# A change to a kernel

A Trainium2 kernel in raw Bass. Each change is traced through the code before it is run; then its result is given, and at the end why.

## The inputs

From the reference program:

~~~python
kernel_name = 'mk_metaformer_d2_conv_nhwc256_r4_c0e1d2'
~~~

The reference program's inputs, by name, type and shape:

~~~text
x: float32 [32, 16, 16, 64]
L0_conv_w1: float32 [3, 3, 64, 64]
L0_conv_b1: float32 [64]
L0_conv_w2: float32 [3, 3, 64, 64]
L0_conv_b2: float32 [64]
L0_ffn_router_w: float32 [8, 64]
L0_ffn_w1: float32 [8, 64, 64]
L0_ffn_b1: float32 [8, 64]
L0_ffn_w2: float32 [8, 64, 64]
L0_ffn_b2: float32 [8, 64]
L1_conv_Wd: float32 [8, 64, 64]
L1_conv_Wc: float32 [64, 512]
L1_conv_bc: float32 [64]
L1_ffn_Wr: float32 [64, 8]
L1_ffn_br: float32 [8]
L1_ffn_W1: float32 [8, 64, 64]
L1_ffn_b1: float32 [8, 64]
L1_ffn_g1: float32 [8, 64]
L1_ffn_be1: float32 [8, 64]
L1_ffn_m1: float32 [8, 64]
L1_ffn_v1: float32 [8, 64]
L1_ffn_W2: float32 [8, 64, 64]
L1_ffn_b2: float32 [8, 64]
L1_ffn_g2: float32 [8, 64]
L1_ffn_be2: float32 [8, 64]
L1_ffn_m2: float32 [8, 64]
L1_ffn_v2: float32 [8, 64]
L1_ffn_Wo: float32 [8, 64, 64]
L1_ffn_bo: float32 [8, 64]
~~~

## The kernel

This version passes the check below. Parts that the changes do not touch are left out, as marked.

~~~python
from contextlib import ExitStack
import concourse.bass as bass
from concourse import mybir
ALU = mybir.AluOpType
ACT = mybir.ActivationFunctionType
AX = mybir.AxisListType
F32 = mybir.dt.float32
F32R = mybir.dt.float32r
P = 128
B, H, W, C = 32, 16, 16, 64
E = 8
T = 4
NP = B // 2
KP = E // 2
CH = P * T
NB = NP // 2
T2 = 2 * T
NG = 4
GP = NP // NG
M = H * W
PADH, PADW = H + 2, W + 2
EPS_C, EPS_T, EPS_BN = 1e-6, 1e-5, 1e-3
ROUNDS = 3
DIRECTIONS = [(0, -1), (1, -1), (1, 0), (1, 1), (0, 1), (-1, 1), (-1, 0), (-1, -1)]
VECS = ["L1_ffn_b1", "L1_ffn_g1", "L1_ffn_be1", "L1_ffn_m1", "L1_ffn_v1",
        "L1_ffn_b2", "L1_ffn_g2", "L1_ffn_be2", "L1_ffn_m2", "L1_ffn_v2"]
ROW = {name: KP * n for n, name in enumerate(VECS)}
ROW_GB1 = KP * len(VECS)
ROW_GB2 = ROW_GB1 + 1
ROW_BC = ROW_GB1 + 2
ROW_ROUTER = ROW_GB1 + 4
ROW_B1 = ROW_ROUTER + E
NROWS = ROW_B1 + E
def wait(eng, sem, value):
    if isinstance(value, int) and value <= 0:
        return
    eng.wait_ge(sem, value)
def rep(ap, axis, n):
    shape = list(ap.shape)
    shape[axis] = n
    return ap.broadcast_to(shape)
def metaformer_kernel(nc, a, out):
    ctx = ExitStack()
    with ctx:
        def sb(name, shape, dt=F32):
            return ctx.enter_context(nc.sbuf_tensor(name, shape, dt))
        sems = {}
        def sem(name):
            sems[name] = ctx.enter_context(nc.semaphore(name))
            return sems[name]
        pair = [ctx.enter_context(nc.psum_tensor(f"pair{i}", [P, 2, 512], F32)) for i in range(4)]
        bank = [pair[i // 2][:, i % 2, :] for i in range(8)]
        x = sb("x", [P, NP, T * C])
        xn = sb("xn", [P, NP, T * C])
# ... lines 55 to 57 left out
        hid1, hid2 = hid[:, 0], hid[:, 1]
        spread = [xs_ffn[:, :, :].rearrange("p e n -> p (e n)").rearrange("p (e i n) -> p e i n", e=E, i=2),
                  hid[:, :, :, :, :].rearrange("p a b c n -> p (a b c n)").rearrange("p (e i n) -> p e i n", e=E, i=2)]
        ident = sb("ident", [P, P])
# ... lines 62 to 111 left out
        YZ = sb("YZ", [P, NP, 2, C])
# ... lines 113 to 124 left out
        xs = sb("xs", [P, 3, CH])
        scaled = sb("scaled", [P, 2, 2, 2, 2 * P])
        yTs = sb("yTs", [P, CH])
        yTf = sb("yTf", [P, 2, 2 * P])
# ... lines 129 to 131 left out
        both = sb("both", [P, T2 * E])
        cw = sb("cw", [P, T2 * E])
        cT = sb("cT", [T2 * E, 2, P])
        c_dram = nc.dram_tensor("c_dram", [NB, 2, E, CH], F32)
# ... lines 136 to 156 left out
        S = sem
# ... lines 158 to 218 left out
        tok_T = S("tok_T")
        tok_T_copied = S("tok_T_copied")
        logits_done = S("logits_done")
        route_step = S("route_step")
# ... lines 223 to 228 left out
        hidden_done = S("hidden_done")
        hidden_gelu = S("hidden_gelu")
        hidden_scaled = S("hidden_scaled")
        second_done = S("second_done")
        moe_y_copied = S("moe_y_copied")
# ... lines 234 to 271 left out
        def blk(t, b):
            return t[:, bass.ds(2 * b, 2), :].rearrange("p i (t c) -> p (i t) c", c=C)
        STEPS = 2 * ROUNDS
        def ns_group(n):
            return 2 * (n // STEPS) + n % 2
        def ns_last(n):
            return n % STEPS >= STEPS - 2
        def z_moves(n):
            return sum(not ns_last(m) for m in range(n))
        GRAM_BANK, Y0_BANK = (0, 1, 6, 6), (2, 3, 6, 6)
        HP = NP // 2
        COL_ZU, COL_W, COL_C1, COL_C2 = 0, 2 * NP, 4 * NP, 6 * NP
        COL_VECS = 8 * NP
        def halves(j):
            return slice(C * j, C * (j + 1))
        def on_diag(t, gr, j):
            return t[halves(j), GP * gr:GP * (gr + 1), halves(j)]
        block = ctx.enter_context(nc.Block())
        @block.sync
        def _(sp):
            for half in range(2):
                first = slice(GP // 2 * half, GP // 2 * (half + 1))
                sp.dma_start(x[:, first, :], x_dram[:, first, :]).then_inc(x_first[half], 16)
            for g in range(1, NG):
                sp.dma_start(x[:, GP * g:GP * (g + 1), :], x_dram[:, GP * g:GP * (g + 1), :]).then_inc(x_in[g], 16)
            sp.dma_start(gw1[:, :], a["L0_conv_w1"][1, 1]).then_inc(w_gate, 16)
            sp.dma_start(gw2[:, :], a["L0_conv_w2"][1, 1]).then_inc(w_gate, 16)
            sp.wait_ge(zeroed, 2)
            for name in VECS:
                sp.dma_start(vec_rows[ROW[name]:ROW[name] + KP, :],
                             a[name].rearrange("(k two) h -> k (two h)", two=2)).then_inc(w_vec, 16)
            for half in range(2):
                s = slice(C * half, C * (half + 1))
                sp.dma_start(vec_rows[ROW_GB1:ROW_GB1 + 1, s], a["L0_conv_b1"].rearrange("(a c) -> a c", a=1)).then_inc(w_vec, 16)
                sp.dma_start(vec_rows[ROW_GB2:ROW_GB2 + 1, s], a["L0_conv_b2"].rearrange("(a c) -> a c", a=1)).then_inc(w_vec, 16)
                sp.dma_start(vec_rows[ROW_ROUTER:ROW_B1, s], a["L0_ffn_router_w"]).then_inc(w_vec, 16)
                sp.dma_start(vec_rows[ROW_B1:NROWS, s], a["L0_ffn_b1"]).then_inc(w_vec, 16)
                sp.dma_start(vec_rows[ROW_BC:ROW_BC + 1, s], a["L1_conv_bc"].rearrange("(a c) -> a c", a=1)).then_inc(w_vec, 16)
            for half in range(2):
                s = slice(C * half, C * (half + 1))
                sp.dma_start(w1f[s, :].rearrange("p (e h) -> p e h", e=E), a["L0_ffn_w1"].rearrange("e c h -> c e h")).then_inc(w_moe, 16)
                sp.dma_start(w2[s, :, :], a["L0_ffn_w2"].rearrange("e h c -> h e c")).then_inc(w_moe, 16)
                sp.dma_start(wd[s, :, :], a["L1_conv_Wd"].rearrange("(k two) c e -> two c k e", two=2)[half]).then_inc(w_conv, 16)
            for th in range(2):
                for it in range(T):
                    first = T * E * th + it
                    sp.dma_start(b2m[first:first + T * (E - 1) + 1:T, T * th + it, :], a["L0_ffn_b2"]).then_inc(w_moe, 16)
            sp.dma_start(wc[:, :, :], a["L1_conv_Wc"].rearrange("o (d e) -> o d e", d=8)).then_inc(w_conv, 16)
            for half in range(2):
                s = slice(C * half, C * (half + 1))
                sp.dma_start(f1f[s, :].rearrange("p (e h) -> p e h", e=E), a["L1_ffn_W1"].rearrange("e c h -> c e h")).then_inc(w_ffn, 16)
                sp.dma_start(f2[s, :, :], a["L1_ffn_W2"].rearrange("(k two) h o -> two h k o", two=2)[half]).then_inc(w_ffn, 16)
                sp.dma_start(fo[s, :, :], a["L1_ffn_Wo"].rearrange("(k two) h c -> two h k c", two=2)[half]).then_inc(w_ffn, 16)
                sp.dma_start(fo2[s, :, :], a["L1_ffn_Wo"].rearrange("e h c -> h e c")).then_inc(w_ffn, 16)
            for part in range(2):
                sp.dma_start(bo[E * part:E * (part + 1), :], a["L1_ffn_bo"]).then_inc(w_ffn, 16)
            sp.dma_start(wr[:, :], a["L1_ffn_Wr"]).then_inc(w_ffn, 16)
            sp.dma_start(br[:, :], rep(a["L1_ffn_br"].rearrange("(a e) -> a e", a=1), 0, P)).then_inc(w_ffn, 16)
            for b in range(NB):
                sp.wait_ge(c_copied, b + 1)
                sp.dma_start(c_dram.ap()[b].rearrange("h e (r n) -> (h e r) n", r=T), cT[:, b % 2, :]).then_inc(c_written, 16)
                sp.wait_ge(c_written, 16 * (b + 1))
                for k in range(KP):
                    wait(sp, hidden_scaled, KP * (b - 2) + k + 1)
                    wait(sp, c_spread[k], 32 * b)
                    for th in range(2):
                        sp.dma_start(spread[b % 2][halves(th), 2 * k:2 * k + 2, :, :].rearrange("p e i n -> p (e i n)"),
                                     rep(c_dram.ap()[b, th, 2 * k:2 * k + 2].rearrange("(a e) n -> a (e n)", a=1), 0, C)).then_inc(c_spread[k], 16)
            for b in range(NB):
                sp.wait_ge(ffn_added, b + 1)
                sp.dma_start(o_dram[:, 2 * b:2 * b + 2, :], x[:, 2 * b:2 * b + 2, :]).then_inc(stored, 16)
            sp.wait_ge(stored, 16 * NB)
        R_U16, R_FEAT, R_FEATT, R_LOG, R_MAX, R_SUB, R_SUM, R_REC, R_W, R_WH, R_WL, R_CTAB = range(1, 13)
        W_GATE, W_VEC, W_MOE, W_CONV, W_FFN = 32, 16 * (len(VECS) + 10), 16 * 12, 48, 16 * 12
        def pair_of(product, n):
            if product == "layer1":
                at = 2 * n - 1 + max(0, (n - 3) // 4) if n else 0
            elif product == "layer2":
                at = 2 * n + 2 + max(0, (n - 2) // 4)
            else:
                at = 9 * n + 13
            return pair[(3, 1, 0)[at % 3]]
        @block.gpsimd
        def _(pool):
            g = nc.gpsimd
            g.memset(neg_half[:, :], -0.5).then_inc(consts, 1)
            g.memset(pos_half[:, :], 0.5).then_inc(consts, 1)
            g.memset(eps_vec[:, 0:T2], EPS_C).then_inc(consts, 1)
            g.memset(eps_vec[:, T2:2 * T2], EPS_T).then_inc(consts, 1)
            g.memset(vec_rows[:, :], 0.0).then_inc(zeroed, 1)
            g.memset(b2m[:, :, :], 0.0).then_inc(zeroed, 1)
            g.memset(ident[:, :], 0.0).then_inc(consts, 1)
            g.memset(two_ident15[:, :], 0.0).then_inc(consts, 1)
            g.memset(two_ident[:, :], 0.0).then_inc(consts, 1)
            g.memset(half_mean[:, :], 0.0).then_inc(consts, 1)
            g.memset(sel_f[:, :, :], 0.0).then_inc(consts, 1)
            g.memset(same_img[:, :], 0.0).then_inc(consts, 1)
            for e in range(E):
                g.memset(rank[:, :].rearrange("p (h e r) -> p h e r", h=2, e=E)[:, :, e, :], float(E - e)).then_inc(consts, 1)
            pool.wait_ge(consts, 18)
            g.memset(same_img[0:C, 0:C], 1.0).then_inc(consts, 1)
            pool.wait_ge(consts, 19)
            g.memset(same_img[C:P, C:P], 1.0).then_inc(consts, 1)
            pool.wait_ge(consts, 20)
            def fill(tile, value, base, pattern):
                return g.affine_select(out=tile, in_=tile, compare_op=ALU.not_equal, fill=value, base=base,
                                       pattern=pattern, channel_multiplier=1)
            fill(ident[:, :], 1.0, 0, [[-1, P]]).then_inc(consts, 1)
            n = 21
            for tile, value, step in ((two_ident, 1.0, (0, -C)), (two_ident15, 1.5, (0, -C)), (half_mean, 1.0 / B, (0, -C, C))):
                for base in step:
                    pool.wait_ge(consts, n)
                    fill(tile[:, :], value, base, [[-1, tile.shape[1]]]).then_inc(consts, 1)
                    n += 1
            for base in (0, -E):
                pool.wait_ge(consts, n)
                fill(sel_f[:, :, :].rearrange("p k (u h) -> p k u h", u=2), 1.0, base, [[-2, KP], [-1, 2], [0, C]]).then_inc(consts, 1)
                n += 1
            pool.wait_ge(zeroed, 2)
            def tok_rstd(gr):
                pool.wait_ge(tok_mean_var, gr + 1)
                wait(pool, tok_rstd_ready, gr)
                g.tensor_scalar(veps[:, :], mv2[:, gr % 2, :, 1], EPS_C, None, ALU.add).then_inc(tok_var_eps, 1)
                pool.wait_ge(tok_var_eps, gr + 1)
                wait(pool, tok_normed, gr)
                g.tensor_tensor(rstd[:, :], veps[:, :], neg_half[:, :], ALU.pow).then_inc(tok_rstd_ready, 1)
            def centre_rows(gr):
                pool.wait_ge(row_mean, gr + 1)
                wait(pool, rows_T, 2 * (gr - 1))
                wait(pool, row_squares, GP * (gr - 1))
                g.tensor_tensor(xcc[gr % 2][:, :, :], xn[:, GP * gr:GP * (gr + 1), :],
                                rep(rmean[:, gr % 2, :].rearrange("p (n o) -> p n o", o=1), 2, M), ALU.subtract).then_inc(rows_centred, 1)
# ... lines 404 to 437 left out
            def moe_x1(b):
                if b >= NB:
                    return
                pool.wait_ge(gate_ready, 1 if b < NB // 2 else 2)
                gx = blk(xn, b).rearrange("p (i t) c -> p i t c", t=T)
                gb = rep(gate[:, 2 * b:2 * b + 2, :].rearrange("p i (o c) -> p i o c", o=1), 2, T)
                g.tensor_tensor(gx, gx, gb, ALU.mult).then_inc(gated, 1)
                pool.wait_ge(gated, b)
                g.tensor_tensor(blk(x, b), blk(x, b), blk(xn, b), ALU.add).then_inc(x1_ready, 1)
            def moe_rstd(b):
                if b >= NB:
                    return
                pool.wait_ge(moe_mean_var, b + 1)
                wait(pool, moe_rstd_ready, b)
                g.tensor_scalar(veps[:, 0:T2], mv[:, 0:T2, 1], EPS_T, None, ALU.add).then_inc(moe_var_eps, 1)
                pool.wait_ge(moe_var_eps, b + 1)
                wait(pool, moe_normed, b)
                g.tensor_tensor(rstd[:, 0:T2], veps[:, 0:T2], neg_half[:, 0:T2], ALU.pow).then_inc(moe_rstd_ready, 1)
            def moe_sub(b):
                if b >= NB:
                    return
                pool.wait_ge(moe_normed, b)
                g.tensor_tensor(xc[:, :, :], blk(x, b), rep(mv[:, 0:T2, 0].rearrange("p (n o) -> p n o", o=1), 2, C),
                                ALU.subtract).then_inc(moe_centred, 1)
# ... lines 462 to 470 left out
            def moe_resid(b):
                if b >= NB:
                    return
                pool.wait_ge(moe_normed, b + 1)
                xb = blk(x, b).rearrange("p (i t) c -> p t i c", i=2)
                g.tensor_tensor(xb, xb, xnb[:, b % 2].rearrange("p (t i) c -> p t i c", i=2), ALU.add).then_inc(moe_residual, 1)
# ... lines 477 to 497 left out
            def ln_scale(st, b):
                pool.wait_ge(ln_var_ready[st], b + 1)
                wait(pool, ln_normed[st], b - 1)
                g.tensor_tensor(ln_rstd[:, st, b % 2, :], ln_var[:, st, b % 2, :], neg_half[:, 0:T2], ALU.pow).then_inc(ln_rstd_ready[st], 1)
# ... lines 502 to 527 left out
        def _(dve):
            v = nc.vector
            def over(col, n, c=C):
                return rep(col.rearrange("p (n o) -> p n o", o=1), 2, c)
# ... lines 532 to 548 left out
            def tok_sub(gr):
                xg = x[:, GP * gr:GP * (gr + 1), :].rearrange("p i (t c) -> p (i t) c", c=C)
                ng = xn[:, GP * gr:GP * (gr + 1), :].rearrange("p i (t c) -> p (i t) c", c=C)
                dve.wait_ge(tok_mean_var, gr + 1)
                v.tensor_tensor(ng, xg, over(mv2[:, gr % 2, :, 0], 16), ALU.subtract).then_inc(tok_centred, 1)
# ... lines 554 to 578 left out
            def diagonals(n):
                gr = ns_group(n)
                dve.wait_ge(ns_YZ_copied, n + 1)
                for j in range(2):
                    last = v.tensor_copy(on_diag(Zd, gr, j), YZ[halves(j), GP * gr:GP * (gr + 1), 1, :])
                last.then_inc(ns_Z_on_diag, 1)
            def row_sums(gr):
                gs = slice(GP * gr, GP * (gr + 1))
                dve.wait_ge(ns_YZ_copied, STEPS * (gr // 2) + STEPS - 1 + gr % 2)
                v.tensor_reduce(u_sum[:, gs], YZ[:, gs, 0, :], AX.X, ALU.add).then_inc(u_summed, 1)
                dve.wait_ge(u_summed, gr + 1)
                own = rep(same_img[:, 0:P:C].rearrange("p (o n) -> p o n", o=1), 1, GP)
                v.tensor_tensor(u_own[:, gs, :], over(u_sum[:, gs], GP, 2), own, ALU.mult).then_inc(u_split, 1)
            def moe_stat(b, t):
                if b >= NB:
                    return
                if t == 0:
                    wait(dve, x1_ready, b)
                    wait(dve, moe_mean_var, b)
                v.bn_stats(stats[:, t, :], blk(x, b)[:, t, :]).then_inc(moe_slot_stats, 1)
            def moe_aggr(b):
                dve.wait_ge(moe_slot_stats, T2 * (b + 1))
                wait(dve, moe_var_eps, b)
                wait(dve, moe_centred, b)
                for t in range(T2):
                    last = v.bn_aggr(mv[:, t, :], stats[:, t, :])
                last.then_inc(moe_mean_var, 1)
            def moe_stats(b):
                for t in range(T2):
                    moe_stat(b, t)
                moe_aggr(b)
            def moe_sub(b):
                dve.wait_ge(moe_mean_var, b + 1)
                wait(dve, moe_normed, b)
                v.tensor_tensor(xc[:, :, :], blk(x, b), over(mv[:, 0:T2, 0], T2), ALU.subtract).then_inc(moe_centred, 1)
            def moe_mult(b):
                u = b % 2
                dve.wait_ge(moe_rstd_ready, b + 1)
                dve.wait_ge(moe_centred, b + 1)
                wait(dve, moe_residual, b - 1)
                wait(dve, tok_T, b - 1)
                v.tensor_tensor(xnb[:, u].rearrange("p (t i) c -> p t i c", i=2), xc[:, :, :].rearrange("p (i t) c -> p t i c", i=2),
                                rep(rstd[:, 0:T2].rearrange("p (i t o) -> p t i o", i=2, o=1), 3, C), ALU.mult).then_inc(moe_normed, 1)
            ROUTE = 16
            def route(b, part, ahead=NB):
                base = ROUTE * b
                lg = bank[7][:, 0:T2 * E]
                mx = lambda i: m12[:, i, :]
                by_e = lambda flat: flat.rearrange("p (h e r) -> p h r e", h=2, e=E)
                bc = lambda col: rep(col.rearrange("p (h r o) -> p h r o", h=2, o=1), 3, E)
                TT = v.tensor_tensor
                def step(n, after):
                    dve.wait_ge(route_step, base + after)
                if part == 0:
                    dve.wait_ge(logits_done, b + 1)
                    v.tensor_reduce(mx(0), by_e(lg), AX.X, ALU.max).then_inc(route_step, 1)
                    moe_stat(ahead, 0)
                    step(2, 1)
                    TT(by_e(raw1), by_e(lg), bc(mx(0)), ALU.is_equal).then_inc(route_step, 1)
                    moe_stat(ahead, 1)
                    step(3, 2)
                    TT(raw1, raw1, rank[:, :], ALU.mult).then_inc(route_step, 1)
                    moe_stat(ahead, 2)
                    step(4, 3)
                    v.tensor_reduce(mx(2), by_e(raw1), AX.X, ALU.max).then_inc(route_step, 1)
                    moe_stat(ahead, 3)
                    step(5, 4)
                    TT(by_e(one1[:, :]), by_e(raw1), bc(mx(2)), ALU.is_equal).then_inc(route_step, 1)
                    moe_stat(ahead, 4)
                    step(6, 5)
                    v.scalar_tensor_tensor(out=tmp, in0=one1[:, :], scalar=-3.0e38, in1=lg, op0=ALU.mult, op1=ALU.add).then_inc(route_step, 1)
                    moe_stat(ahead, 5)
                    step(7, 6)
                    v.tensor_reduce(mx(1), by_e(tmp), AX.X, ALU.max).then_inc(route_step, 1)
                    step(8, 7)
                    wait(dve, route_tanh, b)
                    TT(mx(4), mx(1), mx(0), ALU.subtract).then_inc(route_step, 1)
                    TT(by_e(one2), by_e(tmp), bc(mx(1)), ALU.is_equal).then_inc(route_step, 1)
                if part == 1:
                    step(10, 9)
                    TT(one2, one2, rank[:, :], ALU.mult).then_inc(route_step, 1)
                    moe_stat(ahead, 6)
                    step(11, 10)
                    v.tensor_reduce(mx(3), by_e(one2), AX.X, ALU.max).then_inc(route_step, 1)
                    moe_stat(ahead, 7)
                    step(12, 11)
                    TT(by_e(one2), by_e(one2), bc(mx(3)), ALU.is_equal).then_inc(route_step, 1)
                    step(13, 12)
                    TT(diff, one2, one1[:, :], ALU.subtract).then_inc(route_step, 1)
                    TT(both[:, :], one1[:, :], one2, ALU.add).then_inc(route_step, 1)
                if part == 2:
                    dve.wait_ge(route_tanh, b + 1)
                    step(15, 14)
                    TT(by_e(diff), by_e(diff), bc(mx(5)), ALU.mult).then_inc(route_step, 1)
                    step(16, 15)
                    wait(dve, c_T, b)
                    TT(cw[:, :], diff, both[:, :], ALU.add).then_inc(route_step, 1)
            def moe_add(b):
                dve.wait_ge(moe_y_back, b + 1)
                dve.wait_ge(moe_residual, b + 1)
                xb = x[:, 2 * b:2 * b + 2, :].rearrange("p i n -> p (i n)")
                v.tensor_tensor(xb, xb, bank[7 if b == NB - 1 else 6], ALU.add).then_inc(moe_added, 1)
            def moe_scale(b, k):
                N = KP * b + k
                dve.wait_ge(c_spread[k], 32 * (b + 1))
                dve.wait_ge(hidden_gelu, 2 * N + 2)
                wait(dve, second_done, N - 1)
                v.tensor_tensor(scaled[:, N % 2].rearrange("p u i n -> p i u n"),
                                pair[N % 2][:, :, :].rearrange("p i (u n) -> p i u n", u=2),
                                spread[b % 2][:, 2 * k:2 * k + 2, :, :].rearrange("p u i n -> p i u n"), ALU.mult).then_inc(hidden_scaled, 1)
            def ln_start(st, b):
                if st:
                    dve.wait_ge(mix_added, b + 1)
                else:
                    dve.wait_ge(moe_added, b + 1)
                v.tensor_reduce(ln_sum[:, st, b % 2, :], blk(x, b), AX.X, ALU.add).then_inc(ln_summed[st], 1)
                dve.wait_ge(ln_summed[st], b + 1)
                wait(dve, ln_squared[st], b - 1)
                wait(dve, ln_normed[st], b - 1)
                v.scalar_tensor_tensor(out=ln_c[:, st, b % 2], in0=over(ln_sum[:, st, b % 2, :], T2), scalar=-1.0 / C, in1=blk(x, b),
                                       op0=ALU.mult, op1=ALU.add).then_inc(ln_centred[st], 1)
            def ln_vars(st, b):
                dve.wait_ge(ln_squared[st], b + 1)
                dve.wait_ge(ln_eps, st + 1)
                wait(dve, ln_rstd_ready[st], b - 1)
                v.tensor_reduce(ln_var[:, st, b % 2, :], ln_sq[st], AX.X, ALU.add).then_inc(ln_var_ready[st], 1)
            def ln_mult(st, b):
                dve.wait_ge(ln_rstd_ready[st], b + 1)
                wait(dve, ffn_T if st else mix_T, b - 1)
                xc_ = ln_c[:, st, b % 2].rearrange("p (i t) c -> p t i c", i=2)
                rs_ = rep(ln_rstd[:, st, b % 2, :].rearrange("p (i t o) -> p t i o", i=2, o=1), 3, C)
                v.tensor_tensor(ln_x[:, st, b % 2].rearrange("p (t i) c -> p t i c", i=2), xc_, rs_,
                                ALU.mult).then_inc(ln_last_normed if st else ln_normed[0], 1)
            def mix_add(b):
                dve.wait_ge(mix_back_done, b + 1)
                xb = x[:, 2 * b:2 * b + 2, :].rearrange("p i n -> p (i n)")
                v.tensor_tensor(xb, xb, bank[7], ALU.add).then_inc(mix_added, 1)
            def ns_t(n):
                gr = ns_group(n)
                dve.wait_ge(ns_ZY, n + 1)
                for j in range(2):
                    p = bank[gr % 2][halves(j), 0:GP * C].rearrange("p (i c) -> p i c", c=C)
                    i15 = rep(two_ident15[halves(j), :].rearrange("p (o n) -> p o n", o=1), 1, GP)
                    last = v.scalar_tensor_tensor(out=on_diag(Td, gr, j), in0=p, scalar=-0.5, in1=i15, op0=ALU.mult, op1=ALU.add)
                last.then_inc(ns_T_ready, 1)
            def y_terms(h):
                hs = slice(HP * h, HP * (h + 1))
                dve.wait_ge(u_summed, 2 * h + 2)
                for j in range(2):
                    v.tensor_scalar(yv[:, 1, hs, j], u_sum[halves(j), hs], 1.5 / C, None, ALU.mult).then_inc(y_terms_ready, 1)
                dve.wait_ge(root_trace, 1)
                for j in range(2):
                    v.tensor_copy(yv[:, 0, hs, j], root[halves(j), hs]).then_inc(y_terms_ready, 1)
            def z_columns(h):
                hs = slice(HP * h, HP * (h + 1))
                dve.wait_ge(zu_done, h + 1)
                for j in range(2):
                    c0 = COL_ZU + 2 * HP * h + j
                    v.tensor_copy(z_own[halves(j), hs, j], bank[4][0:C, c0:c0 + 2 * HP - 1:2]).then_inc(zu_split, 1)
            def y_final(h):
                cs_ = slice(2 * HP * h, 2 * HP * (h + 1))
                yf = yv[:, :, :, :].rearrange("p k i j -> p k (i j)")
                dve.wait_ge(yzu_done, h + 1)
                dve.wait_ge(y_terms_ready, 4 * h + 4)
                v.scalar_tensor_tensor(out=yf[:, 2, cs_], in0=bank[4][0:C, COL_W + 2 * HP * h:COL_W + 2 * HP * (h + 1)],
                                       scalar=-0.5 / C, in1=yf[:, 1, cs_], op0=ALU.mult, op1=ALU.add).then_inc(y_ready, 1)
                dve.wait_ge(y_ready, 2 * h + 1)
                v.tensor_tensor(yf[:, 3, cs_], yf[:, 2, cs_], yf[:, 0, cs_], ALU.mult).then_inc(y_ready, 1)
            def gate_rows(h):
                hs = slice(HP * h, HP * (h + 1))
                dve.wait_ge(conv2_tanh, h + 1)
                for j in range(2):
                    v.tensor_scalar(gsig[halves(j), hs], g2[:, hs, j], 0.5, 0.5, ALU.mult, ALU.add).then_inc(gate_rows_ready, 1)
                dve.wait_ge(gate_rows_ready, 3 * h + 2)
                v.tensor_tensor(gspread[:, hs, :], over(gsig[:, hs], HP), rep(two_ident[:, :].rearrange("p (o c) -> p o c", o=1), 1, HP),
                                ALU.mult).then_inc(gate_rows_ready, 1)
# ... lines 755 to 888 left out
            def rstep(n, ins):
                ins.then_inc(rt_vector, 1)
# ... lines 891 to 913 left out
            def spread_in(k):
                dve.wait_ge(rt_spread, k + 1)
                v.tensor_copy(wspread[:, k].rearrange("p u t n -> p (u t n)"), bank[4][:, :]).then_inc(rt_copied_vector, 1)
# ... lines 917 to 929 left out
            def ffn_add(b):
                dve.wait_ge(ffn_y_back, b + 1)
                dve.wait_ge(const_added, b + 1)
                xb = x[:, 2 * b:2 * b + 2, :].rearrange("p i n -> p (i n)")
                v.tensor_tensor(xb, xb, pair_of("back", b)[:, 0, :], ALU.add).then_inc(ffn_added, 1)
# ... lines 935 to 946 left out
        def _(act_e):
            s = nc.scalar
            def z_diagonals(gr):
                act_e.wait_ge(Z0_ready, gr + 1)
                act_e.wait_ge(diag_zero, 1)
                for j in range(2):
                    last = s.activation(on_diag(Zd, gr, j), YZ[halves(j), GP * gr:GP * (gr + 1), 1, :], ACT.Copy)
                last.then_inc(Z0_on_diag, 1)
            def first_y(gr):
                act_e.wait_ge(Y0_done, gr + 1)
                s.activation(YZ[:, GP * gr:GP * (gr + 1), 0, :], bank[Y0_BANK[gr]][:, 0:GP * C].rearrange("p (i c) -> p i c", c=C),
                             ACT.Copy).then_inc(Y0_copied, 1)
# ... lines 959 to 969 left out
            def ns_copy(n):
                gr = ns_group(n)
                act_e.wait_ge(ns_TYTZ, n + 1)
                s.activation(YZ[:, GP * gr:GP * (gr + 1), :, :].rearrange("p i s c -> p (i s c)"), bank[2 + gr % 2][:, :],
                             ACT.Copy).then_inc(ns_YZ_copied, 1)
            def gate_relu(h):
                cs_ = slice(2 * HP * h, 2 * HP * (h + 1))
                act_e.wait_ge(conv1_done, h + 1)
                s.activation(g1[:, cs_], bank[4][0:C, COL_C1 + 2 * HP * h:COL_C1 + 2 * HP * (h + 1)], ACT.Relu,
                             bias=cols[0:C, ROW_GB1:ROW_GB1 + 1]).then_inc(conv1_relu, 1)
            def gate_tanh(h):
                cs_ = slice(2 * HP * h, 2 * HP * (h + 1))
                act_e.wait_ge(conv2_done, h + 1)
                act_e.wait_ge(cols_ready, 2)
                s.activation(g2[:, :, :].rearrange("p i j -> p (i j)")[:, cs_], bank[4][0:C, COL_C2 + 2 * HP * h:COL_C2 + 2 * HP * (h + 1)],
                             ACT.Tanh, scale=0.5, bias=half_gb2[:, 0:1]).then_inc(conv2_tanh, 1)
            def gate_out(h):
                act_e.wait_ge(gate_in_psum, h + 1)
                s.activation(gate[:, HP * h:HP * (h + 1), :].rearrange("p i c -> p (i c)"), bank[5][:, :], ACT.Copy).then_inc(gate_ready, 1)
# ... lines 989 to 1024 left out
            ns_copy(11)
            def evac_x(b):
                act_e.wait_ge(tok_T, b + 1)
                wait(act_e, hidden_done, KP * (b - 2))
                s.activation(xs[:, b % 3, :], bank[6], ACT.Copy).then_inc(tok_T_copied, 1)
            def tanh(b):
                act_e.wait_ge(route_step, 16 * b + 8)
                wait(act_e, route_step, 16 * (b - 1) + 15)
                s.activation(m12[:, 5, :], m12[:, 4, :], ACT.Tanh, scale=0.5).then_inc(route_tanh, 1)
            def c_copy(b):
                act_e.wait_ge(c_T, b + 1)
                wait(act_e, c_written, 16 * (b - 1))
                wait(act_e, second_done, KP * (b - 2) + 1)
                s.activation(cT[:, b % 2, :], bank[7][0:T2 * E, P:2 * P], ACT.Copy, scale=0.5).then_inc(c_copied, 1)
            def evac_y(b):
                act_e.wait_ge(second_done, KP * (b + 1))
                wait(act_e, moe_y_back, b)
                s.activation(yTs[:, :].rearrange("p (h n) -> p h n", h=2), pair[2][:, :, 0:2 * P], ACT.Copy).then_inc(moe_y_copied, 1)
            def gelu(b, k):
                N = KP * b + k
                act_e.wait_ge(hidden_done, N + 1)
                for u in range(2):
                    h = pair[N % 2][:, :, 2 * P * u:2 * P * (u + 1)]
                    e = ROW_B1 + 2 * k + u
                    s.activation(h, h, ACT.Gelu, bias=cols[:, e:e + 1]).then_inc(hidden_gelu, 1)
            def ln_square(st, b):
                act_e.wait_ge(ln_centred[st], b + 1)
                wait(act_e, ln_var_ready[st], b)
                s.activation(ln_sq[st][:, :, 0:C], ln_c[:, st, b % 2], ACT.Square, scale=0.125).then_inc(ln_squared[st], 1)
            def mix_pad(b):
                act_e.wait_ge(mix_T, b + 1)
                wait(act_e, conv_done, b - 1)
                src = bank[6][:, :].rearrange("p (t i r w) -> p i r w t", t=T, i=2, r=H)
                for j in range(2):
                    dst = xp[:, b % 2, 1:H + 1, j, 1:W + 1].rearrange("p r (w t) -> p r w t", t=T)
                    last = s.activation(dst, src[:, j], ACT.Copy)
                last.then_inc(mix_padded, 1)
            def mix_bias(b):
                act_e.wait_ge(conv_done, b + 1)
                wait(act_e, mix_back_done, b - 1)
                for i in range(2):
                    src = pair[2 * (b % 2)][:, i, 0:2 * P].rearrange("p (r j q u) -> p u j r q", r=H, j=2, u=2)
                    for u in range(2):
                        last = s.activation(cvs[:, b % 2, i, u, :].rearrange("p (j r q) -> p j r q", j=2, r=H), src[:, u], ACT.Identity,
                                            bias=cols[:, ROW_BC:ROW_BC + 1])
                last.then_inc(conv_copied, 1)
            def ffn_in(b):
                act_e.wait_ge(ffn_T, b + 1)
                s.activation(xs_ffn[:, b, :], bank[2 + b % 2][:, :], ACT.Copy).then_inc(ffn_T_copied, 1)
            act_e.wait_ge(conv_v, 1)
            s.activation(vconv[:, :, :], bank[7][:, :].rearrange("p (d o) -> p d o", d=8), ACT.Copy).then_inc(conv_vs, 1)
            gate_relu(1)
            gate_tanh(1)
            evac_x(0)
            evac_x(1)
            gate_out(1)
            tanh(0)
            c_copy(0)
            for b in range(NB):
                gelu(b, 0)
                if b == 0:
                    tanh(1)
                if b + 2 < NB:
                    evac_x(b + 2)
                if b == NB - 1:
                    ln_square(0, 0)
                gelu(b, 1)
                if b:
                    evac_y(b - 1)
                if b + 1 < NB:
                    c_copy(b + 1)
                gelu(b, 2)
                if b == NB - 1:
                    ln_square(0, 1)
                gelu(b, 3)
                if b + 2 < NB:
                    tanh(b + 2)
            act_e.wait_ge(consts_v, 1)
            mix_pad(0)
            evac_y(NB - 1)
            ln_square(0, 2)
            for b in range(NB + 3):
                if b + 1 < NB:
                    mix_pad(b + 1)
                if b + 3 < NB:
                    ln_square(0, b + 3)
                if b < NB:
                    mix_bias(b)
                if 1 <= b < NB + 1:
                    ln_square(1, b - 1)
                if b == NB - 1:
                    s.activation(fm[:, 3, :], neg_half[:, 0:T], ACT.Exp).then_inc(rt_exp_table, 1)
                if b >= 3:
                    ffn_in(b - 3)
            def first_relu(n):
                k = n % KP
                act_e.wait_ge(layer1_done, n + 1)
                wait(act_e, layer2_done, n - 1)
                s.activation(hid1[:, n % 2, :, :], pair_of("layer1", n)[:, :, :], ACT.Relu, scale=bn1[:, 0, k:k + 1],
                             bias=bn1[:, 1, k:k + 1]).then_inc(layer1_relu, 1)
            def evac_f(b):
                act_e.wait_ge(layer3_done, KP * (b + 1))
                wait(act_e, ffn_y_back, b)
                s.activation(yTf[:, :, :], pair[2][:, :, 0:2 * P], ACT.Copy).then_inc(ffn_y_copied, 1)
            act_e.wait_ge(bn_step, 11)
            first_relu(0)
            act_e.wait_ge(rt_vector, R_SUB)
            s.activation(fl[:, 2], fl[:, 1], ACT.Exp).then_inc(rt_scalar, 1)
            first_relu(1)
            act_e.wait_ge(rt_tensor, 4)
            s.activation(wT[:, :], bank[1][0:2 * E, :], ACT.Copy).then_inc(rt_scalar, 1)
            for i in range(2):
                act_e.wait_ge(rt_spread, 2 * i + 2)
                s.activation(wspread[:, 2 * i + 1].rearrange("p u t n -> p (u t n)"), bank[5][:, :], ACT.Copy).then_inc(rt_copied_scalar, 1)
            for n in range(2, KP * NB):
                first_relu(n)
                if n > KP and n % KP == 1:
                    evac_f(n // KP - 1)
            evac_f(NB - 1)
        @block.tensor
        def _(pe):
            t = nc.tensor
            def rows_out(gr):
                pe.wait_ge(rows_centred, gr + 1)
                wait(pe, rows_T_copied, 2 * gr)
                for c in range(2):
                    for i in range(GP):
                        last = t.transpose(bank[4 + c][:, P * i:P * (i + 1)], xcc[gr % 2][:, i, P * c:P * (c + 1)], ident[:, :])
                    last.then_inc(rows_T, 1)
                pe.wait_ge(row_squares, GP * (gr + 1))
                wait(pe, trace_read, 2 * gr)
                t.matmul(bank[7][:, GP * gr:GP * (gr + 1)], same_img[:, :], sumsq[:, GP * gr:GP * (gr + 1)],
                         start=True, stop=True).then_inc(trace_done, 1)
            def gram(gr):
# ... lines 1159 to 1166 left out
            def first_product(gr):
                pe.wait_ge(Z0_on_diag, gr + 1)
                for i in range(GP):
                    k = GP * gr + i
                    last = t.matmul(bank[Y0_BANK[gr]][:, C * i:C * (i + 1)], Zd[:, k, :], Ac[:, k, :], start=True, stop=True)
                last.then_inc(Y0_done, 1)
# ... lines 1173 to 1192 left out
            def z_times_u(h):
                for i in range(HP * h, HP * (h + 1)):
                    pe.wait_ge(u_split, i // GP + 1)
                    last = t.matmul(bank[4][0:C, COL_ZU + 2 * i:COL_ZU + 2 * i + 2], YZ[:, i, 1, :], u_own[:, i, :], start=True, stop=True)
                last.then_inc(zu_done, 1)
            def y_times_zu(h):
                pe.wait_ge(zu_split, 2 * h + 2)
                for i in range(HP * h, HP * (h + 1)):
                    last = t.matmul(bank[4][0:C, COL_W + 2 * i:COL_W + 2 * i + 2], YZ[:, i, 0, :], z_own[:, i, :], start=True, stop=True)
                last.then_inc(yzu_done, 1)
            def gate_conv1(h):
                pe.wait_ge(y_ready, 2 * h + 2)
                pe.wait_ge(w_gate, W_GATE)
                t.matmul(bank[4][0:C, COL_C1 + 2 * HP * h:COL_C1 + 2 * HP * (h + 1)], gw1[:, :],
                         yv[:, 3, HP * h:HP * (h + 1), :].rearrange("p i j -> p (i j)"), start=True, stop=True).then_inc(conv1_done, 1)
            def gate_conv2(h):
                cs_ = slice(2 * HP * h, 2 * HP * (h + 1))
                pe.wait_ge(conv1_relu, h + 1)
                t.matmul(bank[4][0:C, COL_C2 + 2 * HP * h:COL_C2 + 2 * HP * (h + 1)], gw2[:, :], g1[:, cs_],
                         start=True, stop=True).then_inc(conv2_done, 1)
            def gate_spread(h):
                pe.wait_ge(gate_rows_ready, 3 * h + 3)
                wait(pe, gate_ready, h)
                t.matmul(bank[5][:, :], same_img[:, :], gspread[:, HP * h:HP * (h + 1), :].rearrange("p i c -> p (i c)"),
                         start=True, stop=True).then_inc(gate_in_psum, 1)
# ... lines 1218 to 1239 left out
            t.transpose(bank[4][:, COL_VECS:COL_VECS + NROWS], vec_rows[:, :], ident[0:NROWS, 0:NROWS]).then_inc(vecs_ready, 1)
            prod_p(4)
            prod_p(5)
            first_product(3)
            prod_yz(4)
            prod_yz(5)
            prod_p(6)
            prod_p(7)
            prod_yz(6)
            pe.wait_ge(cols_ready, 1)
            z_times_u(0)
            pe.wait_ge(w_conv, W_CONV)
            pe.wait_ge(trace_all, 1)
            for k in range(4):
                t.transpose(bank[6][0:C, P * k:P * (k + 1)], wd[:, k, :], ident[:, :])
            for d in range(8):
                last = t.transpose(bank[7][0:C, C * d:C * (d + 1)], wc[:, d, :], ident[0:C, 0:C])
            last.then_inc(conv_wT, 1)
            prod_yz(7)
            y_times_zu(0)
            prod_p(8)
            gate_conv1(0)
            prod_p(9)
            gate_conv2(0)
            prod_yz(8)
            prod_yz(9)
            gate_spread(0)
            prod_p(10)
            prod_p(11)
            prod_yz(10)
            prod_yz(11)
            pe.wait_ge(bn_step, 10)
            pe.wait_ge(conv_wTs, 3)
            for k in range(KP):
                last = t.transpose(bank[6][:, P * k:P * (k + 1)], rep(bn2[:, 0, k:k + 1], 1, P), ident[:, :])
            last.then_inc(s2_spread, 1)
            for d in range(8):
                last = t.matmul(bank[7][:, C * d:C * (d + 1)],
                                wdT[:, d, :, :].rearrange("p o c -> p (o c)"),
                                wcT[:, d, :], start=True, stop=True)
            last.then_inc(conv_v, 1)
            z_times_u(1)
            y_times_zu(1)
            def moe_x(b):
                pe.wait_ge(moe_normed, b + 1)
                wait(pe, tok_T_copied, b)
                wait(pe, moe_added, b - 3)
                for j in range(T):
                    last = t.transpose(bank[6][:, P * j:P * (j + 1)], xnb[:, b % 2, 2 * j:2 * j + 2, :].rearrange("p i c -> p (i c)"), ident[:, :])
                last.then_inc(tok_T, 1)
            def moe_logits(b):
                pe.wait_ge(tok_T_copied, b + 1)
                wait(pe, c_copied, b)
                o = bank[7][:, 0:T2 * E].rearrange("p (h e i u) -> p h u i e", h=2, e=E, i=2)
                for j in range(T):
                    last = t.matmul(o[:, j // 2, j % 2], xs[:, b % 3, P * j:P * (j + 1)], router[:, :, :], start=True, stop=True)
                last.then_inc(logits_done, 1)
            def moe_c(b):
                pe.wait_ge(route_step, 16 * (b + 1))
                t.transpose(bank[7][0:T2 * E, P:2 * P], cw[:, :], ident[:, :]).then_inc(c_T, 1)
            def moe_first(b, k):
                N = KP * b + k
                wait(pe, hidden_scaled, N - 1)
                if k == 0:
                    pe.wait_ge(tok_T_copied, b + 1)
                for u in range(2):
                    e = 2 * k + u
                    for i in range(2):
                        for th in range(2):
                            last = t.matmul(pair[N % 2][halves(th), i, 2 * P * u:2 * P * (u + 1)], w1f[halves(i), C * e:C * (e + 1)],
                                            xs[halves(i), b % 3, 2 * P * th:2 * P * (th + 1)], start=True, stop=True)
                last.then_inc(hidden_done, 1)
            def moe_bias(b):
                wait(pe, moe_y_copied, b)
                pe.wait_ge(c_copied, b + 1)
                for th in (1, 0):
                    for u in range(2):
                        for i in range(2):
                            last = t.matmul(pair[2][halves(i), th, P * u:P * (u + 1)], b2m[:, 4 * th + 2 * i + u, :], cT[:, b % 2, :],
                                            start=(u == 0), stop=False)
                    if th:
                        last.then_inc(bias_in, 1)
            def moe_second(b, k):
                N = KP * b + k
                if k == 0:
                    moe_bias(b)
                pe.wait_ge(hidden_scaled, N + 1)
                for u in range(2):
                    for th in range(2):
                        if k == 0 and u == 0 and th:
                            pe.wait_ge(bias_in, b + 1)
                        for i in range(2):
                            last = t.matmul(pair[2][halves(i), th, 0:2 * P], w2[halves(th), 2 * k + u, :], scaled[halves(th), N % 2, u, i, :],
                                            start=False, stop=(k == KP - 1 and u == 1))
                last.then_inc(second_done, 1)
            def moe_back(b):
                pe.wait_ge(moe_y_copied, b + 1)
                wait(pe, tok_T_copied, min(b + 3, NB))
                if b == NB - 1:
                    pe.wait_ge(c_copied, NB)
                o = bank[7 if b == NB - 1 else 6].rearrange("p (i t c) -> p t i c", i=2, t=T)
                for j in range(T):
                    last = t.transpose(o[:, j], yTs[:, P * j:P * (j + 1)], ident[:, :])
                last.then_inc(moe_y_back, 1)
            def mix_x(b):
                pe.wait_ge(ln_normed[0], b + 1)
                wait(pe, mix_padded, b)
                if b == 0:
                    pe.wait_ge(moe_added, NB - 1)
                for j in range(T):
                    last = t.transpose(bank[6][:, P * j:P * (j + 1)], ln_x[:, 0, b % 2, 2 * j:2 * j + 2, :].rearrange("p i c -> p (i c)"), ident[:, :])
                last.then_inc(mix_T, 1)
            def ffn_x(b):
                if b < NB - 1:
                    pe.wait_ge(ln_normed[1], b + 1)
                else:
                    pe.wait_ge(ln_last_normed, 1)
                wait(pe, ffn_T_copied, b - 1)
                o = bank[2 + b % 2].rearrange("p (j t n) -> p t j n", j=2, t=T)
                for j in range(T):
                    last = t.transpose(o[:, j], ln_x[:, 1, b % 2, 2 * j:2 * j + 2, :].rearrange("p i c -> p (i c)"), ident[:, :])
                last.then_inc(ffn_T, 1)
            def mix_conv(b):
                pe.wait_ge(mix_padded, b + 1)
                wait(pe, conv_copied, b - 1)
                if b == 1:
                    pe.wait_ge(moe_added, NB)
                rows = [xp[halves(i), b % 2].rearrange("p r j w -> p (r j) w") for i in range(2)]
                for d, (dx, dy) in enumerate(DIRECTIONS):
                    for i in range(2):
                        src = rows[i][:, 2 * (1 - dy):2 * (1 - dy + H), 1 - dx:1 - dx + W].rearrange("p a (q h u) -> p h a q u", h=2, u=2)
                        for half in range(2):
                            last = t.matmul(pair[2 * (b % 2)][halves(half), i, 0:2 * P], vconv[halves(i), d, :], src[:, half],
                                            start=(d == 0), stop=(d == 7))
                last.then_inc(conv_done, 1)
            def mix_back(b):
                pe.wait_ge(conv_copied, b + 1)
                wait(pe, mix_added, b)
                o = bank[7].rearrange("p (i h u c) -> p i u h c", i=2, h=2, u=2)
                for i in range(2):
                    for u in range(2):
                        last = t.transpose(o[:, i, u], cvs[:, b % 2, i, u, :], ident[:, :])
                last.then_inc(mix_back_done, 1)
            gate_conv1(1)
            pe.wait_ge(f2_scaled, 2)
            moe_x(0)
            gate_conv2(1)
            pe.wait_ge(conv_vs, 1)
            pe.wait_ge(router_ready, 2)
            moe_logits(0)
            moe_x(1)
            gate_spread(1)
            pe.wait_ge(w_moe, W_MOE)
            pe.wait_ge(ns_YZ_copied, 2 * STEPS)
            moe_first(0, 0)
            moe_first(0, 1)
            pe.wait_ge(gate_ready, 2)
            pe.wait_ge(conv2_tanh, 2)
            moe_c(0)
            moe_logits(1)
            for b in range(NB):
                if b:
                    moe_first(b, 0)
                    moe_second(b - 1, 2)
                if b + 2 < NB:
                    moe_x(b + 2)
                if b:
                    moe_first(b, 1)
                    moe_second(b - 1, 3)
                if b + 1 < NB:
                    moe_c(b + 1)
                moe_first(b, 2)
                moe_second(b, 0)
                if b:
                    moe_back(b - 1)
                if b + 2 < NB:
                    moe_logits(b + 2)
                moe_first(b, 3)
                moe_second(b, 1)
            mix_x(0)
            moe_second(NB - 1, 2)
            moe_second(NB - 1, 3)
            moe_back(NB - 1)
            pe.wait_ge(hidden_gelu, 8 * NB)
            pe.wait_ge(hidden_scaled, KP * NB)
            for b in range(NB + 1):
                if b + 1 < NB:
                    mix_x(b + 1)
                if b < NB:
                    mix_conv(b)
                if b >= 1:
                    mix_back(b - 1)
                if b >= 3:
                    ffn_x(b - 3)
            pe.wait_ge(b2_sel, 4)
            for k in range(KP):
                last = t.matmul(bank[4][0:2 * E, 0:C], b2sel[:, k, :, :].rearrange("p s e -> p (s e)"), fo[:, k, :],
                                start=(k == 0), stop=(k == KP - 1))
            last.then_inc(rt_tensor, 1)
            def ffn1(n):
                b, k = n // KP, n % KP
                if k == 0:
                    pe.wait_ge(ffn_T_copied, b + 1)
                if n > KP and k == 0:
                    pe.wait_ge(ffn_added, b - 1)
                elif n > KP and k == 3:
                    pe.wait_ge(layer1_relu, n)
                else:
                    wait(pe, layer2_scaled, 2 * (n - 2))
                for r in range(2):
                    for u in range(2):
                        e = 2 * k + u
                        last = t.matmul(pair_of("layer1", n)[halves(u), r, :], f1f[halves(r), C * e:C * (e + 1)], xs_ffn[halves(r), b, :],
                                        start=True, stop=True)
                last.then_inc(layer1_done, 1)
            def ffn2(n):
                k = n % KP
                pe.wait_ge(layer1_relu, n + 1)
                if n > KP and k == 2:
                    pe.wait_ge(layer2_scaled, 2 * n)
                for u in range(2):
                    for r in range(2):
                        last = t.matmul(pair_of("layer2", n)[halves(r), u, :], f2[halves(u), k, :], hid1[halves(u), n % 2, r, :],
                                        start=True, stop=True)
                last.then_inc(layer2_done, 1)
            def ffn3(n):
                b, k = n // KP, n % KP
                if k == 0:
                    wait(pe, ffn_y_copied, b)
                pe.wait_ge(layer2_scaled, 2 * n + 2)
                for u in range(2):
                    for r in range(2):
                        for half in range(2):
                            last = t.matmul(pair[2][halves(half), r, 0:2 * P], fo2[halves(r), 2 * k + u, :],
                                            hid2[halves(r), n % 2, u, :].rearrange("p (j h u n) -> p h u j n", j=2, h=2, u=2)[:, half],
                                            start=(k == 0 and u == 0), stop=(k == KP - 1 and u == 1))
                last.then_inc(layer3_done, 1)
            def ffn_back(b):
                pe.wait_ge(ffn_y_copied, b + 1)
                pe.wait_ge(layer2_scaled, 2 * min(KP * b + KP + 1, KP * NB))
                o = pair_of("back", b)[:, 0, :].rearrange("p (r h j c) -> p r j h c", r=2, h=2, j=2)
                for r in range(2):
                    for j in range(2):
                        last = t.transpose(o[:, r, j], yTf[:, r, P * j:P * (j + 1)], ident[:, :])
                last.then_inc(ffn_y_back, 1)
            pe.wait_ge(batch_sum, NB - 2)
            for q in range(2):
# ... lines 1487 to 1514 left out
            def weights_out(k):
                for u in range(2):
                    one = rep(sel[0:2 * E, k, C * u:C * u + 1], 1, P)
                    last = t.matmul(bank[4 + k % 2][:, 2 * P * u:2 * P * (u + 1)], one, wT[:, :].rearrange("p (t n) -> p t n", t=T)[:, :, 0:C],
                                    start=True, stop=True)
                last.then_inc(rt_spread, 1)
# ... lines 1521 to 1545 left out
_INS = ['x', 'L0_conv_w1', 'L0_conv_b1', 'L0_conv_w2', 'L0_conv_b2', 'L0_ffn_router_w', 'L0_ffn_w1', 'L0_ffn_b1',
# ... lines 1547 to 1549 left out
_OUTS = [((32, 16, 16, 64), 'float32')]
def kernel(**inputs):
# ... lines 1552 to 1557 left out
    for name in _INS:
        arr = _np.ascontiguousarray(inputs[name])
        arrays[f"in_{name}_dram"] = arr
        args[name] = nc.dram_tensor(f"in_{name}_dram", arr.shape, _mybir.dt.from_np(arr.dtype), kind="ExternalInput").ap()
    outs = []
    for i, (shape, dtype) in enumerate(_OUTS):
        dt = _mybir.dt.from_np(_np.dtype(dtype))
        outs.append(nc.dram_tensor(f"out_{i}_dram", shape, dt, kind="ExternalOutput").ap())
# ... lines 1566 to 1570 left out
~~~

## The check

Each version is built for the chip and then run in the instruction-level simulator with its race detector on. The run must end, and the outputs must be finite and agree with the reference within bounds. A version can fail by a data race, a semaphore race, a deadlock, NaN or inf, wrong values, a read of memory that it has not written, or a refusal by the build. The simulator fills memory that was never written with NaN and refuses most reads of bytes that still belong to an earlier tile.

## Change 1, to the kernel above

~~~diff
--- before.py
+++ after.py
@@ -332,7 +332,7 @@
                 sp.dma_start(c_dram.ap()[b].rearrange("h e (r n) -> (h e r) n", r=T), cT[:, b % 2, :]).then_inc(c_written, 16)
                 sp.wait_ge(c_written, 16 * (b + 1))
                 for k in range(KP):
-                    wait(sp, hidden_scaled, KP * (b - 2) + k + 1)
+                    wait(sp, hidden_scaled, 2 * (KP * (b - 2) + k + 1))
                     wait(sp, c_spread[k], 32 * b)
                     for th in range(2):
                         sp.dma_start(spread[b % 2][halves(th), 2 * k:2 * k + 2, :, :].rearrange("p e i n -> p (e i n)"),
@@ -681,11 +681,11 @@
             def moe_scale(b, k):
                 N = KP * b + k
                 dve.wait_ge(c_spread[k], 32 * (b + 1))
-                dve.wait_ge(hidden_gelu, 2 * N + 2)
                 wait(dve, second_done, N - 1)
-                v.tensor_tensor(scaled[:, N % 2].rearrange("p u i n -> p i u n"),
-                                pair[N % 2][:, :, :].rearrange("p i (u n) -> p i u n", u=2),
-                                spread[b % 2][:, 2 * k:2 * k + 2, :, :].rearrange("p u i n -> p i u n"), ALU.mult).then_inc(hidden_scaled, 1)
+                for u in range(2):
+                    dve.wait_ge(hidden_gelu, 2 * N + 1 + u)
+                    v.tensor_tensor(scaled[:, N % 2, u], pair[N % 2][:, :, 2 * P * u:2 * P * (u + 1)],
+                                    spread[b % 2][:, 2 * k + u], ALU.mult).then_inc(hidden_scaled, 1)
             def ln_start(st, b):
                 if st:
                     dve.wait_ge(mix_added, b + 1)
@@ -1299,7 +1299,7 @@
                 t.transpose(bank[7][0:T2 * E, P:2 * P], cw[:, :], ident[:, :]).then_inc(c_T, 1)
             def moe_first(b, k):
                 N = KP * b + k
-                wait(pe, hidden_scaled, N - 1)
+                wait(pe, hidden_scaled, 2 * (N - 1))
                 if k == 0:
                     pe.wait_ge(tok_T_copied, b + 1)
                 for u in range(2):
@@ -1323,8 +1323,8 @@
                 N = KP * b + k
                 if k == 0:
                     moe_bias(b)
-                pe.wait_ge(hidden_scaled, N + 1)
                 for u in range(2):
+                    pe.wait_ge(hidden_scaled, 2 * N + 1 + u)
                     for th in range(2):
                         if k == 0 and u == 0 and th:
                             pe.wait_ge(bias_in, b + 1)
@@ -1421,7 +1421,7 @@
             moe_second(NB - 1, 3)
             moe_back(NB - 1)
             pe.wait_ge(hidden_gelu, 8 * NB)
-            pe.wait_ge(hidden_scaled, KP * NB)
+            pe.wait_ge(hidden_scaled, 2 * KP * NB)
             for b in range(NB + 1):
                 if b + 1 < NB:
                     mix_x(b + 1)
~~~

### Trace

1. The hunks, in diff order.
 - Sync queue: the wait before refilling `spread[b % 2]` changes from `KP * (b - 2) + k + 1` to twice that, on `hidden_scaled`.
 - `moe_scale`: the single multiply over `pair[N % 2]` becomes two, one per `u`. Each waits for `hidden_gelu` at `2 * N + 1 + u` and increments `hidden_scaled`. It touches `scaled[:, N % 2, u]`, columns `2P*u : 2P*(u+1)` of both banks of the pair, and `spread[b % 2][:, 2 * k + u]`.
 - `moe_first`: wait becomes `2 * (N - 1)`.
 - `moe_second`: the wait moves inside the `u` loop as `2 * N + 1 + u`.
 - Tail of the MoE on the tensor queue: wait becomes `2 * KP * NB`.

2. Counts on `hidden_scaled`. Unit N now adds 2, so after unit N both halves are done at 2N+2. NB is 8 and KP is 4, so N runs 0 to 31 and the total is 64.
 - Sync, b=0 and 1: the value is at most 0 for every k (b=1, k=3 gives 2·0), so no wait. b=2, k=0: 2·1=2, which is unit 0 complete, the reader of `spread[0]` elements 0 and 1. b=5, k=2: 2·15=30, unit 14 = (b=3, k=2) complete. b=7, k=3: 2·24=48, unit 23 = (5,3) complete. Each value matches the slot's previous reader.
 - `moe_first`: N=0 and 1 do not wait. N=2 waits for 2, unit 0 complete, which held `pair[0]`. N=15 waits for 28, unit 13 complete. N=31 waits for 60, unit 29 complete. All correct.
 - `moe_second`: N=0 waits for 1 then 2. N=15 waits for 31 then 32. N=31 waits for 63 then 64. The matmuls for `u` read only `scaled[halves(th), N % 2, u, i, :]`, which the awaited increment covers.
 - The tail waits for 64, the exact total.
 All increments come from one strict FIFO engine, so no two sources can meet a threshold in different ways. The counts close.

3. Shapes and legality. `scaled[:, N % 2, u]` is [128, 2, 256]. `pair[N % 2][:, :, 256u:256u+256]` is [128, 2, 256]. `spread` views as `p e i n`; an expert row carries CH = 512 values in the refill, so i=2 and n=256, and `spread[b % 2][:, 2 * k + u]` is [128, 2, 256]. The old `p u i n -> p i u n` arrangement put expert u, pair member i, at pair column `256u+n` of bank i; the new slices give the same mapping. There is one PSUM input and one SBUF input, and the output goes to SBUF. The Trainium skill allows at most one tensor input from PSUM on the Vector engine, which this keeps. Values and operands are sound.

4. Reuse of `scaled`. Unit N overwrites slot N%2, last read by `moe_second` of unit N-2. The kept line `wait(dve, second_done, N - 1)` requires N-1 completions, which includes unit N-2: N=2 waits for 1, N=31 waits for 30. While the tensor engine reads `u` = 0, the vector engine writes `u` = 1, which is disjoint SBUF. This closes.

5. Could the split deadlock? `gelu` needs only `hidden_done`, and `moe_scale` for u=0 needs one increment fewer than before. `moe_second` issues at the same place and needs `hidden_scaled` at most 2N+2, which `moe_scale` supplies without waiting for unit N's `second_done`. No new edge points backwards. This closes.

6. The early read of the pair. The producer is
 `h = pair[N % 2][:, :, 2 * P * u:2 * P * (u + 1)]`
 `s.activation(h, h, ACT.Gelu, ...).then_inc(hidden_gelu, 1)`, once for u=0 and once for u=1.
 Data dependence: the u=0 multiply waits for 2N+1, so columns 0:256 of both banks hold their GELU result when read. The bytes written by the second GELU are columns 256:512. There is no byte overlap.

7. Does that close the access at bank level? `pair[i]` is [128, 2, 512] fp32, so index 1 selects the bank, 2 KiB each. The `u` halves are column halves *within* each bank, not separate banks.
 Trip N=0: `pair[0]` is banks 0 and 1. The first GELU reads and writes columns 0:256 of banks 0 and 1 and raises `hidden_gelu` to 1. The scalar engine then goes straight to the second GELU on columns 256:512 of the same two banks; no wait stands between the two `activation` calls. Once its other waits are met, the vector engine passes `dve.wait_ge(hidden_gelu, 1)` and reads columns 0:256 of banks 0 and 1, all 128 partitions.
 Trip N=15 is the same with `pair[1]`, banks 2 and 3, at value 31. Trip N=31 has value 63, banks 2 and 3.

8. Does any other line order the vector read after the second GELU? The remaining waits are `c_spread[k]` at 32(b+1), from the sync queue's transfers, and `second_done` at N-1, which concerns unit N-2. Neither depends on unit N's second GELU. The issue of `gelu(b, k)` does not wait for `moe_scale` of that unit either. So the ScalarE access and the VectorE access to the same bank and quadrants are unordered in both directions. The removed `dve.wait_ge(hidden_gelu, 2 * N + 2)` was the line that ordered them.

9. Is a same-bank, different-column pair a fault? The Trainium skill's PSUM page states that two different engines on one bank and 32-partition quadrant at once raise `PSUM_COLLISION`, disjoint columns included, and that colliding reads return wrong data. It tells authors to guard PSUM by bank and quadrant rather than by address. The printed code follows that: `moe_logits` writes bank 7 columns 0:64 yet waits for `c_copied`, whose reader uses columns 128:256. Both accesses in step 7 cover all four quadrants, so the quadrant exception does not help.

10. Remaining places. The tensor engine writes `pair[(N + 1) % 2]` and `pair[2]`, banks apart from `pair[N % 2]`; `moe_first(N+2)` waits for both halves of N. The sync refill waits for both multiplies. The end of the MoE waits for all 64. Nothing further appears.

11. Weighing. Counts, shapes, slot reuse and progress all hold. The one fault is that the u=0 multiply reads banks 2(N%2) and 2(N%2)+1 while the u=1 GELU may be reading and writing the same banks, with no semaphore between them, in every unit from N=0. Since the scalar engine starts the second GELU as soon as the first is issued, overlap is likely whenever the spread data is already present, and the pair is unordered on any schedule. The forecast is a PSUM bank conflict between the scalar and vector engines, reported as a data race.

Verdict before the run: it fails with a data race (chance of passing: 8 in 100).

### Result

The version failed with a data race.

~~~text
PsumBankConflict: PSUM bank conflict (core 0): DVE READ(pair1) and the earlier Activation WRITE(pair1) both use PSUM bank 2, partitions 0-31, and nothing orders them: the earlier instruction is Activation instruction #71 and engine DVE is only synchronized with Activation instructions through #70.
Prior Instruction I-2187 : ACT Activation out=[dt.float32@pair1_set+256:[[1024, 128], [512, 2], [1, 256]]] in=[dt.float32@pair1_set+256:[[1024, 128], [512, 2], [1, 256]], dt.float32@cols_set+55:[[60, 128], [1, 1]], 1, 0] func=ActivationFunctionType.Gelu  update:S[hidden_gelu]++1
Current Instruction I-1147 : DVE TensorTensor wait:S[hidden_gelu]>=3 out=[dt.float32@scaled_set+1024:[[2048, 128], [1, 512]]] in=[dt.float32@pair1_set:[[1024, 128], [512, 2], [1, 256]], dt.float32@xs_ffn_set+1024:[[4096, 128], [1, 512]]] op=AluOpType.mult  update:S[hidden_scaled]++1
~~~

## Trying a fix

Step 7 found this fault. The message shows unit N=1: the multiply's `hidden_gelu` wait of 3 lets DVE read `pair1` columns 0:256 in bank 2, unordered with Activation #71, the second GELU at offset 256. Both multiplies need the full count, 2N+2.

~~~diff
--- before.py
+++ after.py
@@ -684,5 +684,5 @@
                 wait(dve, second_done, N - 1)
                 for u in range(2):
-                    dve.wait_ge(hidden_gelu, 2 * N + 1 + u)
+                    dve.wait_ge(hidden_gelu, 2 * N + 2)
                     v.tensor_tensor(scaled[:, N % 2, u], pair[N % 2][:, :, 2 * P * u:2 * P * (u + 1)],
                                     spread[b % 2][:, 2 * k + u], ALU.mult).then_inc(hidden_scaled, 1)
~~~

Both GELUs of a unit now finish before either multiply reads the pair, and `moe_first` still waits for both multiplies before the banks are refilled. The split multiply and the per-half waits in `moe_second` stay. No new cycle arises, since the second GELU waits for neither multiply. The remaining risk is a left-out wait on `hidden_scaled` with an old count, or a second fault that the bank conflict hid; both look unlikely. Chance of passing: 92 in 100.

The patched version passed the check.

The pass confirms that waiting for both GELUs of a unit clears the conflict, and that the check finds no second fault behind it; the patched version was not run on a chip. The patch cures the fault. It gives up the overlap of the u=0 multiply with the second GELU, and keeps the split multiply and the per-half waits in `moe_second`. In the u=1 pass the wait repeats a count already met.

## Why change 1 failed

The deciding rule is that accesses of two engines to PSUM must be kept apart by bank and quadrant, not by bytes. It stands on the Trainium skill's PSUM page, and the check enforces it. Before the change, `dve.wait_ge(hidden_gelu, 2 * N + 2)` protected the read: it stood ahead of one multiply over the whole pair.

A chip would be harmed whenever the accesses overlap. The skill measured `PSUM_COLLISION` between ScalarE and VectorE on one bank and quadrant, with colliding reads mostly wrong; a write that collided only with a read, as the GELU's write does with this multiply's read, landed intact. The second GELU also reads the bank, and that read can collide with the multiply's read, so the values it computes from can be wrong too.

On a chip. A chip run of this version was not run.

The trace in hindsight. The forecast was right. Step 7 decided it, by seeing that the `u` halves are column halves of the same two banks, and step 9 supplied the bank rule.

Recounting step 2 confirms 32 units, 64 increments, and refill waits of 2, 30 and 48. Step 4's 1 and 30 also hold. The patched version leaves these counts unchanged, and it passed.

Steps 8 and 11 partly rest on left-out lines: "in every unit from N=0" and "on any schedule" weigh only `moe_scale`'s own waits. The places where DVE calls it are not printed, so an earlier DVE wait could order some units. The message proves N=1 only. It settles that no earlier wait orders that unit's second GELU.

To carry over. When a PSUM consumer is split so that it starts after the first of two producer instructions on another engine, map both halves to bank and quadrant. Column halves of one bank still need the early read and the second producer instruction to be ordered, which the wait for the second producer instruction does here.
